# A change to a kernel

A Trainium2 kernel in raw Bass. Each change is traced through the code before it is run; then its result is given, and at the end why.

## The inputs

The reference program's inputs, by name, type and shape:

~~~text
x: float32 [2, 512, 128]
cond_1024: float32 [2, 128]
L0_cond_w_q: float32 [128, 128]
L0_cond_b_q: float32 [128]
L0_cond_w_k: float32 [128, 128]
L0_cond_b_k: float32 [128]
L0_cond_w_v: float32 [128, 128]
L0_cond_b_v: float32 [128]
L0_cond_w_o: float32 [128, 128]
L0_cond_b_o: float32 [128]
L0_cond_w_f1: float32 [128, 512]
L0_cond_b_f1: float32 [512]
L0_cond_w_f2: float32 [512, 128]
L0_cond_b_f2: float32 [128]
L0_cond_w_ada: float32 [128, 768]
L0_cond_b_ada: float32 [768]
L0_ffn_wqkv: float32 [2, 128, 1536]
L0_ffn_q_scale: float32 [2, 64]
L0_ffn_k_scale: float32 [2, 64]
L0_ffn_wo: float32 [2, 512, 128]
L0_ffn_ln_g: float32 [2, 128]
L0_ffn_ln_b: float32 [2, 128]
L0_ffn_w1: float32 [2, 128, 682]
L0_ffn_b1: float32 [2, 682]
L0_ffn_w2: float32 [2, 341, 128]
L0_ffn_b2: float32 [2, 128]
~~~

## The kernel

This version passes the check below. Parts that the changes do not touch are left out, as marked.

~~~python
import math
from contextlib import ExitStack
import concourse.bass as bass
from concourse import mybir
F32 = mybir.dt.float32
F16 = mybir.dt.float16
BF16 = mybir.dt.bfloat16
I32 = mybir.dt.int32
ALU = mybir.AluOpType
ACT = mybir.ActivationFunctionType
AXX = mybir.AxisListType.X
P = 128
EPS = 1e-7
MAX_TANH = 0.99998998641967773438
MAX_ARTANH = 0.5 * math.log((1 + MAX_TANH) / (1 - MAX_TANH))
EXP_SCALE_BITS = 12
RSQRT_MAGIC = 0x5F1FFFF9
RSQRT_C = (3 / 8) ** 0.2
RSQRT_MUL = -0.703952253 * RSQRT_C
RSQRT_ADD = 1.68191391 * RSQRT_C
SMALL_NORM = 1 / 32
SMALL_RATIO = math.atanh(SMALL_NORM) / SMALL_NORM
# ... lines 23 to 27 left out
):
    B, S, D = x.shape
    TB = S // P
    T = B * TB
    H, HD = 16, D // 16
    G = H // 4
    FF = w_f1.shape[1]
    FC = FF // P
    beta = lambda a, b: math.exp(math.lgamma(a) + math.lgamma(b) - math.lgamma(a + b))
    RATIO = beta(HD / 2, 0.5) / beta(D / 2, 0.5)
    DEPTH, _, QKV = wqkv.shape
    INNER = QKV // 3
    LD = q_scale.shape[1]
    LH = INNER // LD
    PAIRS = LH // 2
    WIN = P // 2
    NW = T * 2
    HID = w2.shape[1]
    HC = [(c, min(P, HID - c)) for c in range(0, HID, P)]
    NH = len(HC)
    QK_SCALE = 8.0
    with ExitStack() as ctx:
        def sb(name, shape, dt=F32):
            return ctx.enter_context(nc.sbuf_tensor(name, shape, dt))
        def sem(name):
            return ctx.enter_context(nc.semaphore(name))
        bank = ctx.enter_context(nc.psum_tensor("bank", [P, 8, 512], F32))
        def bk(i, n=512):
            return bank[:, i, 0:n]
        eye_f = sb("eye_f", [P, P])
        eye_h = sb("eye_h", [P, P], F16)
        eye_b = sb("eye_b", [P, P], BF16)
        shift_f = sb("shift_f", [P, 2, P])
        pick_f = sb("pick_f", [P, P])
        ones_col = sb("ones_col", [P, 1])
        mask_f = sb("mask_f", [P, 2, P])
        mask_b = sb("mask_b", [P, 2, P], BF16)
        cond_T = sb("cond_T", [P, B])
        b_f1_sb = sb("b_f1_sb", [P, FC])
        x_in = sb("x_in", [P, T, D])
        xr = sb("xr", [P, T, D])
        bn6 = sb("bn6", [P, T, 12])
        mean_var = sb("mean_var", [P, T, 2])
        sml = sb("sml", [P, 32, 8])
        root_l = sb("root_l", [P, 4 * LH])
        root_f = sb("root_f", [P, B, TB * 3 * (H + 1)])
        h_mod = sb("h_mod", [P, T, D])
        hT = sb("hT", [P, T * P])
        room_q = sb("room_q", [P, PAIRS * NW * P])
        room_k = sb("room_k", [P, PAIRS * B * (S + WIN)])
        room_v = sb("room_v", [P, 2 * T * LH * (LD + 1)])
        room_r = sb("room_r", [P, 12 * 512])
        room_s = sb("room_s", [P, 8 * 512])
        def carve(room):
            at = [0]
            def take(pattern, n, **sizes):
                a = room[:, at[0]:at[0] + n].rearrange(f"p ({pattern}) -> p {pattern}", **sizes)
                at[0] += n
                return a
            return take
        room_w = sb("room_w", [P, 4224])
        room_a = sb("room_a", [P, B * 6 * D + 512])
# ... lines 90 to 103 left out
        probs = take("r i n", 6 * 512, r=3, i=2)
        o_raw = take("n", 512)
        den_r = take("n", 512)
        o_T = take("g n", G * S, g=G)
        head_f = sb("head_f", [P, B, TB, 3 * H])
        all_f = sb("all_f", [P, B, TB, 3])
# ... lines 110 to 130 left out
        u_qkv = room_s[:, 0:T * 3 * D].rearrange("p (b t h d) -> p b t h d", b=B, t=TB, d=HD)
        q_blk = room_q[:, :].rearrange("p (b r w c) -> p b r w c", b=B, r=PAIRS, c=P)
        k_loc = room_k[:, :].rearrange("p (b r n) -> p b r n", b=B, r=PAIRS)
        v_loc = room_v[:, :].rearrange("p (b k t h d) -> p b k t h d", b=B, k=2, t=TB, d=LD + 1)
# ... lines 135 to 139 left out
        qk_sq = take("r n", 2 * 2 * INNER, r=2)
        wqkv_sb = sb("wqkv_sb", [P, QKV])
        wo_sb = sb("wo_sb", [P, 2, 2, D])
        w1_sb = sb("w1_sb", [P, 2 * HID])
        w2_sb = sb("w2_sb", [P, NH, D])
        b1_sb = sb("b1_sb", [P, DEPTH, 2, NH])
        b2_sb = sb("b2_sb", [P, DEPTH, D])
        ln_gb = sb("ln_gb", [P, 2, DEPTH])
        rope_l = sb("rope_l", [P, DEPTH, 4, TB, LD])
        scale_sb = room_m[:, 0:DEPTH * 4 * LD].rearrange("p (l k d) -> p l k d", l=DEPTH, k=4)
        hs_T = room_m[:, 0:B * (S + 1)].rearrange("p (b n) -> p b n", b=B)
        norm_sq = sb("norm_sq", [P, T, 2 * LH])
        norm_r = sb("norm_r", [P, T, 2 * LH])
        row_max = sb("row_max", [P, 2, PAIRS])
        o_den = sb("o_den", [P, 2, PAIRS])
        take = carve(room_w)
        s_rel = take("k r c", 2 * PAIRS * P, k=2, r=PAIRS)
        p_loc = take("k r c", 2 * PAIRS * P, k=2, r=PAIRS)
        pT_loc = take("k r c", 2 * PAIRS * P, k=2, r=PAIRS)
        oT_loc = take("k r a c", 2 * 4 * P, k=2, r=2, a=2)
        take = carve(room_a)
        gate_T = take("k n", NH * S, k=NH)
        o_loc = take("k r d", 2 * PAIRS * LD, k=2, r=PAIRS)
        ff_T = room_r[:, 0:B * NH * S].rearrange("p (b c n) -> p b c n", b=B, c=NH)
        names = """consts w_a_in x_in_s ffw_in lw_in eyes cond_rep_s ada_mm ada_used ada_s dve_step act_step
        kpad_0 kpad_1 zero_s
        scores_mm probs_s pv_mm oraw_s den_mm oT_s wo_mm a_s
        h2_s h2T_mm h2T_s z_mm z_s zsq_mm z2_mm z2_used x2_s out_s tanh_in_0 tanh_in_1 tanh_s_0 tanh_s_1 ln_num_0 ln_num_1 ln_num_all ln_den_0 ln_den_1 ln_den_all
        rope_in room_0 room_1 rope_s lwt lw_qkv lw_wo lw_ff lT_mm lT_s lqk_mm lqk_s lv_mm lv_s lsq_s lred_s lc_s lx_s lrot_s lqkT_mm lqkT_s
        ls_mm lmax_s lrel_s lp_s lpT_mm lpT_s lpv_mm lo_s loT_mm loT_s lwo_mm lx1_s lsh_mm lhn_s lhT_mm lhT_s
        la_mm lg_mm lgate_s lff_s lf2_mm lx2_s""".split()
        for b in range(B):
            names += [f"{n}_{b}" for n in "hmod hT_mm hT qkv_mm u usq usum split qkT_mm qkT".split()]
        q = {n: sem(n) for n in names}
        kpad_s = [q["kpad_0"], q["kpad_1"]]
        NB = NW // B
        pre_bank = lambda b: 6 - 2 * b
        post_bank = lambda b: 6 if b == 0 else 0
        PLACES = (0.0, 0.65), (0.7, 1.7), (1.0, 1.7)
        Z = 29 + 1.25 * FC
        NS = G * TB * 2
        LENGTH = dict(pre=14 + 2 * TB, att=NS + 5, post=Z + 16, rope=TB + 4, win=NB + 5, feed=NH + 6)
        def spread(part, kind, a=0.0, b=1.0):
            here = end = step = 0.0
            for y in part:
                if y is None:
                    here = min(here + step, end)
                elif isinstance(y, tuple):
                    here, end, step = y[0], y[1], (y[1] - y[0]) / y[2]
                else:
                    here, end, step = y, y, 0.0
                yield a + (b - a) * here / LENGTH[kind]
        def one_after_another(*parts):
            for part in parts:
                yield from part
        def together(*parts):
            live = [[next(part), k, part] for k, part in enumerate(parts)]
            while live:
                first = min(live, key=lambda p: p[:2])
                at = next(first[2], None)
                if at is None:
                    live.remove(first)
                else:
                    first[0] = at
        def schedule(pre, att, post, rope_part, windows, feed):
            together(spread(pre(0), "pre"), spread(pre(1), "pre", 0.03, 1.03))
            together(spread(att(0), "att"))
            together(spread(att(1), "att", *PLACES[0]), spread(post(0), "post"), spread(post(1), "post", *PLACES[1]),
                     spread(rope_part(0, 0), "rope", *PLACES[2]))
            together(spread(windows(0, 0), "win"), spread(rope_part(0, 1), "rope"))
            for l in range(DEPTH - 1):
                for b in range(B):
                    together(spread(windows(l + b, 1 - b), "win"),
                             one_after_another(spread(feed(l, b), "feed", 0.0, 0.5), spread(rope_part(l + 1, b), "rope", 0.5, 1.0)))
            together(spread(windows(DEPTH - 1, 1), "win"), spread(feed(DEPTH - 1, 0), "feed"))
            together(spread(feed(DEPTH - 1, 1), "feed"))
        block = ctx.enter_context(nc.Block())
        @block.sync
        def _(sp):
            row = lambda a, n: a.rearrange("(o n) -> o n", o=1).to_broadcast([P, n])
            sp.dma_start(x_in[:, :, :], x.rearrange("b (t p) d -> p (b t) d", p=P)).then_inc(q["x_in_s"], 16)
            sp.dma_start(eye_f[:, :], eye).then_inc(q["consts"], 16)
            sp.dma_start(shift_f[:, :, :], shift.rearrange("k p m -> p k m")).then_inc(q["consts"], 16)
            sp.dma_start(pick_f[:, :], denom_pick).then_inc(q["consts"], 16)
            sp.dma_start(mask_f[:, :, :], masks.rearrange("k p m -> p k m")).then_inc(q["consts"], 16)
            sp.dma_start(cond_T[:, :], cond_1024).then_inc(q["consts"], 16)
            sp.dma_start(w_ada_sb[:, :], w_ada).then_inc(q["w_a_in"], 16)
            sp.dma_start(b_ada_sb[:, :], row(b_ada, 6 * D)).then_inc(q["w_a_in"], 16)
            for i, (w, b) in enumerate(((w_q, b_q), (w_k, b_k), (w_v, b_v))):
                sp.dma_start(w_qkv_sb[:, i * D:(i + 1) * D], w).then_inc(q["w_a_in"], 16)
                sp.dma_start(b_qkv_sb[:, i * D:(i + 1) * D], row(b, D)).then_inc(q["w_a_in"], 16)
            sp.wait_ge(q["zero_s"], 3)
            for j in range(4):
                sp.dma_start(w_o_sb[32 * j:32 * j + HD, :, :],
                             w_o.rearrange("(g j d) n -> j d g n", g=G, j=4)[j]).then_inc(q["ffw_in"], 16)
# ... lines 235 to 269 left out
                for j in range(4):
                    r = slice(32 * j, 32 * j + 32)
                    sp.dma_start(k_pad[r, b, :, j, :], k_T[r, :, b * S:(b + 1) * S]).then_inc(kpad_s[b], 16)
            for l in range(1, DEPTH):
                layer_weights(l)
            sp.wait_ge(q["lx2_s"], 1 + B * DEPTH)
            sp.dma_start(out.rearrange("b (t p) d -> p (b t) d", p=P), xr[:, :, :]).then_inc(q["out_s"], 16)
            sp.wait_ge(q["out_s"], 16)
        @block.gpsimd
        def _(pool):
            nc.gpsimd.memset(v_aug[:, :, :, :], 0.0).then_inc(q["zero_s"], 1)
            nc.gpsimd.memset(w_o_sb[:, :, :], 0.0).then_inc(q["zero_s"], 1)
            pool.wait_ge(q["zero_s"], 2)
            nc.gpsimd.memset(v_aug[:, :, :, HD:HD + 1], 1.0).then_inc(q["zero_s"], 1)
            nc.gpsimd.memset(k_pad[:, :, :, :, :].rearrange("p b g j t -> p (b g j t)").bitcast(I32), 0).then_inc(q["zero_s"], 1)
            pool.wait_ge(q["rope_in"], 16 * (1 + 6 * DEPTH))
            for l in range(DEPTH):
                for k in range(4):
                    nc.gpsimd.tensor_tensor(rope_l[:, l, k, :, :], rope_l[:, DEPTH - 1, k, :, :],
                                            scale_sb[:, l, k, :].unsqueeze(1).to_broadcast([P, TB, LD]), ALU.mult).then_inc(q["rope_s"], 1)
            def zeros(b):
                done = q[f"room_{b}"]
                nc.gpsimd.memset(k_loc[:, b, :, 0:WIN], 0.0).then_inc(done, 1)
                nc.gpsimd.memset(v_loc[:, b, 0, 0, :, 0:LD], 0.0).then_inc(done, 1)
                nc.gpsimd.memset(v_loc[:, b, :, :, :, LD:LD + 1], 1.0).then_inc(done, 1)
                pool.wait_ge(done, 4)
                nc.gpsimd.memset(hs_T[P // 2:P, b, 0:1], 0.0).then_inc(done, 1)
            pool.wait_ge(q["scores_mm"], NS)
            nc.gpsimd.memset(q_blk[:, 0], 0.0).then_inc(q["room_0"], 1)
            pool.wait_ge(q["oT_s"], B * G)
            zeros(0)
            pool.wait_ge(q["wo_mm"], B)
            for l in range(DEPTH):
                for n in range(T):
                    i = l * T + n
                    if i == TB:
                        pool.wait_ge(q["x2_s"], B)
                        nc.gpsimd.memset(q_blk[:, 1], 0.0).then_inc(q["room_1"], 1)
                        zeros(1)
                    pool.wait_ge(q["lqk_s"], 2 * (i + 1))
                    if i >= 2:
                        pool.wait_ge(q["lx_s"], i - 1)
                    for k in range(2):
                        pool_src = qk_raw[:, i % 2, k * INNER:(k + 1) * INNER].rearrange("p (h a d) -> p h a d", h=LH, a=2)
                        last = nc.gpsimd.tensor_tensor(
                            qk_cross[:, i % 2, k * INNER:(k + 1) * INNER].rearrange("p (h a d) -> p h a d", h=LH, a=2),
                            pool_src[:, :, ::-1, :],
                            rope_l[:, l, 2 + k, n % TB, :].rearrange("p (a d) -> p a d", a=2).unsqueeze(1)
                            .to_broadcast([P, LH, 2, LD // 2]), ALU.mult)
                    last.then_inc(q["lc_s"], 1)
        @block.tensor
        def _(pe):
            pe.wait_ge(q["consts"], 80)
            pe.wait_ge(q["eyes"], 1)
            pe.wait_ge(q["w_a_in"], 16 * 8)
            def transpose_mod(b, dst):
                for t in range(TB):
                    last = nc.tensor.transpose(bank[:, dst, t * P:(t + 1) * P], h_mod[:, b * TB + t, :], eye_f[:, :])
                return last
            def pre(b):
                lo = pre_bank(b)
                if b == 0:
                    yield 0
                    for c in range(B):
                        pe.wait_ge(q["cond_rep_s"], c + 1)
                        for half in range(2):
                            last = nc.tensor.matmul(bk(2 * c + half, 3 * D), cond_rep[:, c, :],
                                                    w_ada_sb[:, half * 3 * D:(half + 1) * 3 * D], start=True, stop=True)
                        last.then_inc(q["ada_mm"], 1)
                yield 4
                pe.wait_ge(q[f"hmod_{b}"], 1)
                transpose_mod(b, lo).then_inc(q[f"hT_mm_{b}"], 1)
                for t in range(TB):
                    yield 5 + t
                    n = b * TB + t
                    if t == 0:
                        pe.wait_ge(q[f"hT_{b}"], 1)
                    if t >= 2:
                        pe.wait_ge(q[f"u_{b}"], t - 1)
                    nc.tensor.matmul(bk(lo + 1 - t % 2, 3 * D), hT[:, n * P:(n + 1) * P], w_qkv_sb[:, :],
                                     start=True, stop=True).then_inc(q[f"qkv_mm_{b}"], 1)
                for t in range(TB):
                    yield 14 + 2 * t
                    pe.wait_ge(q[f"split_{b}"], t + 1)
                    if t >= 2:
                        pe.wait_ge(q[f"qkT_{b}"], 2 * (t - 1))
                    dst = bank[:, lo + t % 2, :].bitcast(F16)
                    for i, sp_t in enumerate((q_split, k_split)):
                        for g in range(G):
                            c = (i * G + g) * P
                            last = nc.tensor.transpose(dst[:, c:c + P],
                                                       sp_t[:, b, 4 * g:4 * g + 4, :, :].rearrange("p a b c -> p (a b c)"),
                                                       eye_h[:, :])
                    last.then_inc(q[f"qkT_mm_{b}"], 1)
            steps = [(g, kt, hp) for g in range(G) for kt in range(TB) for hp in range(2)]
            def scores(b, i):
                g, kt, hp = steps[i]
                n = b * NS + i
                if i == 0:
                    pe.wait_ge(q["ada_s"], B)
# ... lines 370 to 374 left out
                for i in range(2):
                    j = 2 * hp + i
                    last = nc.tensor.matmul(bk(2 * (n % 2) + i), k_pad[:, b, g, j, kt * P:(kt + 1) * P],
                                            q_T[:, g, b * S:(b + 1) * S], start=True, stop=True)
                last.then_inc(q["scores_mm"], 1)
            def weigh(b, i):
                g, kt, hp = steps[i]
                n = b * NS + i
                bg = b * G + g
                pe.wait_ge(q["probs_s"], n + 1)
                if kt == 0 and hp == 0 and bg >= 2:
                    pe.wait_ge(q["oT_s"], bg - 1)
                for i in range(2):
                    j = 2 * hp + i
# ... lines 389 to 391 left out
                last.then_inc(q["pv_mm"], 1)
            def att(b):
                per = TB * 2
                for i in range(NS + 5):
                    yield i
                    if i < NS:
                        scores(b, i)
                    if 2 <= i < NS + 2:
                        weigh(b, i - 2)
                    if i >= per + 4 and (i - 4) % per == 0:
                        bg = b * G + (i - 4) // per - 1
                        pe.wait_ge(q["oraw_s"], bg + 1)
                        nc.tensor.matmul(bk(4 + bg % 2), pick_f[:, :], o_raw[:, :], start=True, stop=True).then_inc(q["den_mm"], 1)
            def post(b):
                lo = post_bank(b)
                for t in range(TB):
                    yield t
                    if t == 0:
                        pe.wait_ge(q["oT_s"], G * (b + 1))
                        pe.wait_ge(q["ffw_in"], 16 * 9)
                    for g in range(G):
                        last = nc.tensor.matmul(bank[:, lo, t * P:(t + 1) * P], o_T[:, g, t * P:(t + 1) * P],
                                                w_o_sb[:, g, :], start=(g == 0), stop=(g == G - 1))
                last.then_inc(q["wo_mm"], 1)
                yield 28
                pe.wait_ge(q["h2_s"], b + 1)
                transpose_mod(b, lo + 1).then_inc(q["h2T_mm"], 1)
                for c in range(FC):
                    yield 29 + 1.25 * c
                    n = b * FC + c
                    if c == 0:
                        pe.wait_ge(q["h2T_s"], b + 1)
                    if c >= 2:
                        pe.wait_ge(q["z_s"], 2 * (n - 1))
                    nc.tensor.matmul(bk(lo + c % 2), w_f1_sb[:, c * P:(c + 1) * P], hT[:, b * S:(b + 1) * S],
                                     start=True, stop=True).then_inc(q["z_mm"], 1)
                yield Z
                pe.wait_ge(q["z_s"], 2 * FC * (b + 1))
                for t in range(TB):
                    for c in range(FC):
                        last = nc.tensor.matmul(bank[:, lo, t:t + 1], z_sq[b][:, c, t * P:(t + 1) * P], ones_col[:, :],
                                                start=(c == 0), stop=(c == FC - 1))
                last.then_inc(q["zsq_mm"], 1)
                for t in range(TB):
                    yield Z + 1 + 0.8 * t
                    for c in range(FC):
                        last = nc.tensor.matmul(bank[:, lo + 1, t * P:(t + 1) * P], z_T[b][:, c, t * P:(t + 1) * P],
                                                w_f2_sb[:, c, :], start=(c == 0), stop=(c == FC - 1))
                last.then_inc(q["z2_mm"], 1)
            def rope_part(l, b):
                m = l * B + b
                yield 0
                if m == 0:
                    pe.wait_ge(q["lwt"], 16 * (DEPTH + 3))
                else:
                    pe.wait_ge(q["lqkT_s"], m * TB)
                    pe.wait_ge(q["lv_s"], m * TB)
                if b == 0:
                    pe.wait_ge(q["lw_qkv"], 16 * (l + 1))
                pe.wait_ge(q["x2_s"], b + 1) if l == 0 else pe.wait_ge(q["lx2_s"], m - B + 1)
                for t in range(TB):
                    last = nc.tensor.transpose(bank[:, 7, t * P:(t + 1) * P], xr[:, b * TB + t, :], eye_f[:, :])
                last.then_inc(q["lT_mm"], 1)
                for t in range(TB + 3):
                    i = m * TB + t
                    if t < TB:
                        for k in range(2):
                            yield 1 + t + k / 3
                            if t == 0 and k == 0:
                                pe.wait_ge(q["lT_s"], m + 1)
                            if i >= 1:
                                pe.wait_ge(q["lsq_s"], 2 * i + k - 1)
                            if t >= 4:
                                pe.wait_ge(q["lqkT_s"], i - 3)
                            nc.tensor.matmul(bk(5 + k), hs_T[:, b, t * P:(t + 1) * P],
                                             wqkv_sb[:, k * INNER:(k + 1) * INNER], start=True, stop=True).then_inc(q["lqk_mm"], 1)
                        yield 1 + t + 2 / 3
                        if i >= 1:
                            pe.wait_ge(q["lv_s"], i)
                        nc.tensor.matmul(bk(7), hs_T[:, b, t * P:(t + 1) * P], wqkv_sb[:, 2 * INNER:],
                                         start=True, stop=True).then_inc(q["lv_mm"], 1)
                    if t >= 3:
                        yield 1 + t + 0.9
                        i = m * TB + t - 3
                        pe.wait_ge(q["lrot_s"], i + 1)
                        pe.wait_ge(q["lsq_s"], 2 * (m * TB + min(t, TB - 1) + 1))
                        if i >= 1:
                            pe.wait_ge(q["lqkT_s"], i)
                        for c in range(2 * PAIRS):
                            last = nc.tensor.transpose(bank[:, 5 + c // PAIRS, (c % PAIRS) * P:(c % PAIRS + 1) * P],
                                                       qk_rot[:, i % 4, c * P:(c + 1) * P], eye_f[:, :])
                        last.then_inc(q["lqkT_mm"], 1)
# ... lines 484 to 588 left out
        def _(act):
# ... lines 590 to 595 left out
            def tanh(b, step):
                tiles = slice(b * TB, (b + 1) * TB)
                act.wait_ge(q[f"tanh_in_{b}"], step)
                nc.scalar.activation(sml[:, 9, tiles], sml[:, 8, tiles], ACT.Tanh).then_inc(q[f"tanh_s_{b}"], 1)
            def pre(b):
                if b == 0:
                    yield 0
                    logs("all", slice(0, T))
                lo = pre_bank(b)
                yield 4
                act.wait_ge(q[f"hT_mm_{b}"], 1)
                nc.scalar.activation(hT[:, b * S:(b + 1) * S], bk(lo), ACT.Copy).then_inc(q[f"hT_{b}"], 1)
                for t in range(TB):
                    yield 5 + t
                    act.wait_ge(q[f"u_{b}"], t + 1)
                    if t >= 2:
                        act.wait_ge(q[f"usum_{b}"], t - 1)
                    nc.scalar.activation(sq[:, b, t % 2, :], u_qkv[:, b, t, :, :].rearrange("p h d -> p (h d)"),
                                         ACT.Square).then_inc(q[f"usq_{b}"], 1)
                for t in range(TB):
                    yield 14 + 2 * t
                    n = b * TB + t
                    act.wait_ge(q[f"qkT_mm_{b}"], t + 1)
                    src = bank[:, lo + t % 2, :].bitcast(F16).rearrange("p (i g t) -> p i g t", i=2, g=G)
                    nc.scalar.activation(q_T[:, :, n * P:(n + 1) * P], src[:, 0, :, :], ACT.Copy).then_inc(q[f"qkT_{b}"], 1)
                    nc.scalar.activation(k_T[:, :, n * P:(n + 1) * P], src[:, 1, :, :], ACT.Copy).then_inc(q[f"qkT_{b}"], 1)
            def att(b):
                for i in range(NS):
                    yield i
                    n = b * NS + i
                    act.wait_ge(q["scores_mm"], n + 1)
                    if n >= 3:
                        act.wait_ge(q["pv_mm"], n - 2)
                    nc.scalar.activation(probs[:, n % 3, :, :], bank[:, 2 * (n % 2):2 * (n % 2) + 2, :], ACT.Exp,
                                         scale=2.0 ** (-2 * EXP_SCALE_BITS) / math.sqrt(HD)).then_inc(q["probs_s"], 1)
            def post(b):
                yield 5
                act.wait_ge(q["wo_mm"], b + 1)
                nc.scalar.activation(a_sb[:, b, :, :].rearrange("p t d -> p (t d)"), bk(post_bank(b)), ACT.Copy).then_inc(q["a_s"], 1)
                yield 11
                tanh(b, 1)
                yield 19
                logs(b, slice(b * TB, (b + 1) * TB))
                yield 28
                act.wait_ge(q["h2T_mm"], b + 1)
                nc.scalar.activation(hT[:, b * S:(b + 1) * S], bk(post_bank(b) + 1), ACT.Copy).then_inc(q["h2T_s"], 1)
                for c in range(FC):
                    yield 29 + 1.25 * c
                    n = b * FC + c
                    act.wait_ge(q["z_mm"], n + 1)
                    nc.scalar.activation(z_T[b][:, c, :], bk(post_bank(b) + c % 2), ACT.Identity, bias=b_f1_sb[:, c:c + 1]).then_inc(q["z_s"], 1)
                    nc.scalar.activation(z_sq[b][:, c, :], bk(post_bank(b) + c % 2), ACT.Square, bias=b_f1_sb[:, c:c + 1]).then_inc(q["z_s"], 1)
                yield Z + 12
                tanh(b, 2)
            def rope_part(l, b):
                m = l * B + b
                yield 0
                if l == 0:
                    act.wait_ge(q[f"room_{b}"], 5)
                act.wait_ge(q["lT_mm"], m + 1)
                nc.scalar.activation(hs_T[0:Hf, b, 0:S], bank[0:Hf, 7, :], ACT.Copy)
                nc.scalar.activation(hs_T[Hf:P, b, 1:S + 1], bank[Hf:P, 7, :], ACT.Copy).then_inc(q["lT_s"], 1)
                for t in range(TB + 3):
                    i = m * TB + t
                    if t < TB:
                        for k in range(2):
                            yield 1 + t + k / 3
                            if i >= 2 and k == 0:
                                act.wait_ge(q["lx_s"], i - 1)
                                act.wait_ge(q["lred_s"], i - 1)
                            act.wait_ge(q["lqk_mm"], 2 * i + k + 1)
                            part = slice(k * INNER, (k + 1) * INNER)
                            nc.scalar.activation(qk_raw[:, i % 2, part], bk(5 + k), ACT.Copy).then_inc(q["lqk_s"], 1)
                            nc.scalar.activation(qk_sq[:, i % 2, part], bk(5 + k), ACT.Square).then_inc(q["lsq_s"], 1)
                        yield 1 + t + 2 / 3
                        act.wait_ge(q["lv_mm"], i + 1)
                        vs = bk(7).rearrange("p (h d) -> p h d", d=LD)
                        nc.scalar.activation(v_loc[:, b, 1, t, :, 0:LD], vs, ACT.Copy)
                        if t < TB - 1:
                            nc.scalar.activation(v_loc[WIN:P, b, 0, t + 1, :, 0:LD], vs[WIN:P], ACT.Copy)
                        nc.scalar.activation(v_loc[0:WIN, b, 0, t, :, 0:LD], vs[0:WIN], ACT.Copy).then_inc(q["lv_s"], 1)
                    if t >= 3:
                        yield 1 + t + 0.9
                        i, t3 = i - 3, t - 3
                        act.wait_ge(q["lqkT_mm"], i + 1)
                        qs = bk(5).rearrange("p (r w c) -> p r w c", r=PAIRS, w=2)
                        nc.scalar.activation(q_blk[0:Hf, b, :, 2 * t3:2 * t3 + 2, 0:WIN], qs[0:Hf], ACT.Copy)
                        nc.scalar.activation(q_blk[Hf:P, b, :, 2 * t3:2 * t3 + 2, WIN:P], qs[Hf:P], ACT.Copy)
                        nc.scalar.activation(k_loc[:, b, :, WIN + t3 * P:WIN + (t3 + 1) * P],
                                             bk(6).rearrange("p (r c) -> p r c", r=PAIRS), ACT.Copy).then_inc(q["lqkT_s"], 1)
            def windows(l, b):
                m = l * B + b
                for w in range(NB + 3):
                    if w < NB:
                        yield w
                        j = m * NB + w
                        act.wait_ge(q["lrel_s"], j + 1)
                        if j >= 2:
                            act.wait_ge(q["lpT_mm"], j - 1)
                        to = p_loc[:, j % 2, :, :].rearrange("p r (k c) -> p r k c", k=2)
                        if w % 2 == 0:
                            to = to[:, :, ::-1, :]
                        nc.scalar.activation(to, s_rel[:, j % 2, :, :].rearrange("p r (k c) -> p r k c", k=2), ACT.Exp,
                                             scale=QK_SCALE).then_inc(q["lp_s"], 1)
                    if 1 <= w <= NB:
                        yield w + 0.3
                        j = m * NB + w - 1
                        act.wait_ge(q["lpT_mm"], j + 1)
                        if j >= 2:
                            act.wait_ge(q["lpv_mm"], j - 1)
                        nc.scalar.activation(pT_loc[:, j % 2, :, :].rearrange("p r c -> p (r c)"), bk(2), ACT.Copy).then_inc(q["lpT_s"], 1)
                    if 3 <= w:
                        yield w + 0.8
                        j = m * NB + w - 3
                        i = j // 2
                        act.wait_ge(q["loT_mm"], j + 1)
                        if i >= 2:
                            act.wait_ge(q["lwo_mm"], i - 1)
                        nc.scalar.activation(oT_loc[:, i % 2, :, :, (j % 2) * WIN:(j % 2 + 1) * WIN],
                                             bk(4, 2 * P).rearrange("p (r a c) -> p r a c", r=2, a=2), ACT.Copy).then_inc(q["loT_s"], 1)
            def feed(l, b):
                m = l * B + b
                yield 3
                act.wait_ge(q["lhT_mm"], m + 1)
                nc.scalar.activation(hT[:, b * S:(b + 1) * S], bk(6), ACT.Identity, scale=ln_gb[:, 0, l:l + 1],
                                     bias=ln_gb[:, 1, l:l + 1]).then_inc(q["lhT_s"], 1)
                yield 5
                if m:
                    act.wait_ge(q["lff_s"], m * NH)
                for c, (c0, cn) in enumerate(HC):
                    act.wait_ge(q["lg_mm"], m * NH + c + 1)
                    nc.scalar.activation(gate_T[0:cn, c, :], bank[0:cn, 5 + c, :], ACT.Gelu,
                                         bias=b1_sb[0:cn, l, 1, c:c + 1]).then_inc(q["lgate_s"], 1)
            schedule(pre, att, post, rope_part, windows, feed)
        @block.vector
        def _(dve):
            chain = [0]
            v = nc.vector
            def link(ins):
                chain[0] += 1
                here = chain[0]
                ins.then_inc(q["dve_step"], 1)
                yield
                dve.wait_ge(q["dve_step"], here)
            def publish(ins, sem, value):
                ins.then_inc(sem, 1)
                yield
                dve.wait_ge(sem, value)
            def tt(o, a, b, op):
                yield from link(v.tensor_tensor(o, a, b, op))
            def ts(o, a, s1, op0, s2=None, op1=ALU.bypass):
                yield from link(v.tensor_scalar(o, a, s1, s2, op0, op1))
            def stt(o, a, sc, b, op0, op1):
                yield from link(v.scalar_tensor_tensor(o, a, sc, b, op0, op1))
            def rsqrt(*roots):
                for o, a, f in roots:
                    last = v.tensor_scalar(o.bitcast(I32), a.bitcast(I32), -0.5, float(RSQRT_MAGIC), ALU.mult, ALU.add)
                yield from link(last)
                for add in (RSQRT_ADD, None):
                    for o, a, f in roots:
                        last = v.tensor_tensor(f, o, o, ALU.mult)
                    yield from link(last)
                    for o, a, f in roots:
                        if add:
                            last = v.scalar_tensor_tensor(f, f, RSQRT_MUL, a, ALU.mult, ALU.mult)
                        else:
                            last = v.tensor_tensor(f, f, a, ALU.mult)
                    yield from link(last)
                    if add is None:
                        for o, a, f in roots:
                            last = v.scalar_tensor_tensor(f, f, -10 / 3 * RSQRT_C ** 2, f, ALU.add, ALU.mult)
                        yield from link(last)
                    for o, a, f in roots:
                        last = v.scalar_tensor_tensor(o, f, add or 5 * RSQRT_C ** 4, o, ALU.add, ALU.mult)
                    yield from link(last)
            dve.wait_ge(q["consts"], 80)
            v.tensor_copy(eye_h[:, :], eye_f[:, :])
            v.tensor_copy(eye_b[:, :], eye_f[:, :])
            v.tensor_copy(mask_b[:, :, :], mask_f[:, :, :])
            v.memset(ones_col[:, :], 1.0).then_inc(q["eyes"], 1)
            dve.wait_ge(q["eyes"], 1)
            for b in range(B):
                v.tensor_copy(cond_rep[:, b, :], cond_T[:, b:b + 1].to_broadcast([P, P])).then_inc(q["cond_rep_s"], 1)
            def moments(src, t0, n):
                for t in range(t0, t0 + n):
                    last = v.bn_stats(bn6[:, t, 0:6], src[:, t, :])
                yield from link(last)
                for t in range(t0, t0 + n):
                    last = v.bn_aggr(mean_var[:, t, :], bn6[:, t, 0:6])
                yield from link(last)
            def inverse_std(which, t0, n, half=0, end=0):
                mean, var = mean_var[:, t0:t0 + n, 0], mean_var[:, t0:t0 + n, 1]
                r = lambda k: sml[:, k, t0:t0 + n]
                f = root_f[:, t0 // TB, 0:n]
                yield from tt(r(1), mean, mean, ALU.mult)
                yield from tt(r(1), r(1), var, ALU.add)
                yield from ts(r(1), r(1), float(D), ALU.mult, EPS * EPS, ALU.max)
                yield from rsqrt((r(4), r(1), f))
                yield from stt(r(5), r(1), 1.0, r(4), ALU.mult, ALU.mult)
                yield half, end, 20
                v.tensor_scalar(r(0), r(5), SMALL_NORM, MAX_TANH, ALU.max, ALU.min).then_inc(q[f"ln_num_{which}"], 1)
                dve.wait_ge(q[f"ln_num_{which}"], 1)
                yield from ts(r(6), r(1), SMALL_NORM ** 2, ALU.min)
                yield from stt(r(6), r(6), 3.75, r(6), ALU.add, ALU.mult)
                K = 2 * SMALL_RATIO
                yield from ts(r(6), r(6), -4 / 45 * K, ALU.mult, K, ALU.add)
                yield from tt(r(6), r(6), r(0), ALU.mult)
                dve.wait_ge(q[f"ln_den_{which}"], 1)
                yield from tt(r(5), r(2), r(3), ALU.subtract)
                yield from link(v.reciprocal(r(4), r(5)))
                yield from tt(r(6), r(6), r(4), ALU.mult)
                yield from stt(r(6), r(6), 1e-6, r(6), ALU.mult, ALU.mult)
                yield from tt(r(6), r(6), var, ALU.add)
                yield from rsqrt((r(5), r(6), f))
            def modulate(src, b, k_scale_row, k_shift_row, done=None):
                for t in range(TB):
                    last = v.tensor_scalar(h_mod[:, b * TB + t, :], src[:, b * TB + t, :], mean_var[:, b * TB + t, 0:1],
                                           sml[:, 5, b * TB + t:b * TB + t + 1], ALU.subtract, ALU.mult)
                yield from link(last)
                hb = h_mod[:, b * TB:(b + 1) * TB, :]
                wide = lambda k: ada[:, b, k, :].unsqueeze(1).to_broadcast([P, TB, D])
                yield from tt(hb, hb, wide(k_scale_row), ALU.mult)
                yield from link(v.tensor_tensor(hb, hb, wide(k_shift_row), ALU.add))
                tiles = slice(b * TB, (b + 1) * TB)
                for t in range(b * TB, (b + 1) * TB):
                    last = v.tensor_tensor_reduce(out=junk[:, b, t % TB, :], in0=h_mod[:, t, :], in1=h_mod[:, t, :],
                                                  scale=1.0, scalar=0.0, op0=ALU.mult, op1=ALU.add,
                                                  accum_out=sml[:, 6, t:t + 1])
                yield from link(last)
                yield from ts(sml[:, 6, tiles], sml[:, 6, tiles], EPS * EPS, ALU.max)
                yield from rsqrt((sml[:, 7, tiles], sml[:, 6, tiles], root_f[:, b, 0:TB]))
                last = v.tensor_scalar(sml[:, 7, tiles], sml[:, 7, tiles], MAX_ARTANH, 1.0, ALU.mult, ALU.min)
                if done is None:
                    yield from link(last)
                else:
                    yield from publish(last, done, 1)
            def sum_squares(b, t):
                dve.wait_ge(q[f"usq_{b}"], t + 1)
                v.tensor_reduce(head_sq[:, b, t, :], sq[:, b, t % 2, :].rearrange("p (h d) -> p h d", d=HD),
                                AXX, ALU.add).then_inc(q[f"usum_{b}"], 1)
            def pre(b):
                if b == 0:
# ... lines 838 to 842 left out
                    for c in range(B):
                        dve.wait_ge(q["ada_mm"], c + 1)
                        for half in range(2):
                            last = v.tensor_tensor(ada[:, c, 3 * half:3 * half + 3, :].rearrange("p k d -> p (k d)"),
                                                   bk(2 * c + half, 3 * D), b_ada_sb[:, half * 3 * D:(half + 1) * 3 * D], ALU.add)
                        yield from link(last)
                        for k in (1, 4):
                            last = v.tensor_scalar(ada[:, c, k, :], ada[:, c, k, :], 1.0, None, ALU.add)
# ... lines 851 to 854 left out
                for t in range(TB):
                    yield 5 + t
                    dve.wait_ge(q[f"qkv_mm_{b}"], t + 1)
                    v.scalar_tensor_tensor(u_qkv[:, b, t, :, :].rearrange("p h d -> p (h d)"), bk(pre_bank(b) + 1 - t % 2, 3 * D),
                                           sml[:, 7, b * TB + t:b * TB + t + 1], b_qkv_sb[:, :], ALU.mult, ALU.add).then_inc(q[f"u_{b}"], 1)
                    if t:
# ... lines 861 to 865 left out
                flat = lambda a: a[:, b, :, :].rearrange("p t h -> p (t h)")
                yield from link(v.tensor_reduce(all_sq[:, b, :, :].rearrange("p t i -> p (t i)"),
                                     head_sq[:, b, :, :].rearrange("p t (i h) -> p (t i) h", h=H), AXX, ALU.add))
                v.tensor_scalar(flat(head_sq), flat(head_sq), EPS * EPS, None, ALU.max)
# ... lines 870 to 874 left out
                hf = head_f[:, b, :, :].rearrange("p t (i h) -> p (t i) h", h=H)
                yield from tt(hf, hf, all_f[:, b, :, :].rearrange("p t i -> p (t i)").unsqueeze(2).to_broadcast([P, TB * 3, H]), ALU.min)
                v.tensor_scalar(head_f[:, b, :, 0:2 * H], head_f[:, b, :, 0:2 * H], 2.0 ** EXP_SCALE_BITS, None, ALU.mult)
                yield from ts(head_f[:, b, :, 2 * H:3 * H], head_f[:, b, :, 2 * H:3 * H], 1.0 / RATIO, ALU.mult)
                if b == 0:
                    dve.wait_ge(q["zero_s"], 3)
                for t in range(TB):
                    yield 13 + 2 * t, 14 + 2 * t, 3
                    n = b * TB + t
                    v.tensor_tensor(v_aug[:, n, :, 0:HD], u_qkv[:, b, t, 2 * H:3 * H, :],
                                    head_f[:, b, t, 2 * H:3 * H].unsqueeze(2).to_broadcast([P, H, HD]), ALU.mult)
                    if t >= 1:
                        dve.wait_ge(q[f"qkT_mm_{b}"], t)
                    qf, kf = qk_f[:, b, 0:H, :], qk_f[:, b, H:2 * H, :]
                    qs, ks = q_split[:, b, :, :, :], k_split[:, b, :, :, :]
                    yield from tt(qk_f[:, b, :, :], u_qkv[:, b, t, 0:2 * H, :],
                       head_f[:, b, t, 0:2 * H].unsqueeze(2).to_broadcast([P, 2 * H, HD]), ALU.mult)
                    twice = lambda a: a.unsqueeze(2).to_broadcast([P, H, 2, HD])
                    v.tensor_copy(qs[:, :, 0:2, :], twice(qf))
                    yield from link(v.tensor_copy(ks[:, :, 0:3:2, :], twice(kf)))
                    v.tensor_tensor(qs[:, :, 2:4, :], twice(qf), qs[:, :, 0:2, :], ALU.subtract)
                    v.tensor_tensor(ks[:, :, 1:4:2, :], twice(kf), ks[:, :, 0:3:2, :], ALU.subtract).then_inc(q[f"split_{b}"], 1)
            def att(b):
                per = TB * 2
                for g in range(G):
                    bg = b * G + g
                    yield per * (g + 1) + 1
                    dve.wait_ge(q["pv_mm"], (bg + 1) * per)
                    v.tensor_copy(o_raw[:, :], bk(4 + bg % 2)).then_inc(q["oraw_s"], 1)
                    yield per * (g + 1) + 4
                    dve.wait_ge(q["den_mm"], bg + 1)
                    yield from link(v.reciprocal(den_r[:, :], bk(4 + bg % 2)))
                    if b >= 1 and g == 0:
                        dve.wait_ge(q["wo_mm"], b)
                    yield from publish(v.tensor_tensor(o_T[:, g, :], o_raw[:, :], den_r[:, :], ALU.mult), q["oT_s"], bg + 1)
            def mobius_step(b, k_gate, x_old, x_new, step, half, end, done=None):
                r = lambda k: sml[:, k, b * TB:(b + 1) * TB]
                w = w_sb[b]
                gate = ada[:, b, k_gate, :].unsqueeze(1).to_broadcast([P, TB, D])
                yield from tt(w[:, :, :], a_sb[:, b, :, :], gate, ALU.mult)
                for t in range(TB):
                    xt = x_old[:, b * TB + t, :]
                    for i, (k, l, m) in enumerate(((10, a_sb[:, b, t, :], a_sb[:, b, t, :]), (11, w[:, t, :], w[:, t, :]),
                                    (12, xt, w[:, t, :]), (13, xt, xt))):
                        last = v.tensor_tensor_reduce(out=junk[:, b, 4 * t + i, :], in0=l, in1=m, scale=1.0, scalar=0.0,
                                                      op0=ALU.mult, op1=ALU.add, accum_out=sml[:, k, b * TB + t:b * TB + t + 1])
                yield from link(last)
                two = lambda k: sml[:, k:k + 2, b * TB:(b + 1) * TB]
                yield from ts(two(14), two(10), EPS * EPS, ALU.max)
                yield from rsqrt((two(16), two(14), root_f[:, b, 0:2 * TB].rearrange("p (k t) -> p k t", k=2)))
                v.tensor_scalar(r(19), r(13), -1.0, 1.0, ALU.mult, ALU.add)
                v.tensor_scalar(r(18), r(16), MAX_ARTANH, 1.0, ALU.mult, ALU.min)
                yield from tt(r(11), r(15), r(17), ALU.mult)
                yield half
                v.tensor_tensor(r(8), r(11), r(18), ALU.mult).then_inc(q[f"tanh_in_{b}"], 1)
                yield half, end, 9
                dve.wait_ge(q[f"tanh_s_{b}"], step)
                v.tensor_tensor(r(15), r(9), r(17), ALU.mult)
                yield from tt(r(11), r(9), r(9), ALU.mult)
                v.scalar_tensor_tensor(r(12), r(12), 2.0, r(15), ALU.mult, ALU.mult)
                yield from tt(r(17), r(13), r(11), ALU.mult)
                v.scalar_tensor_tensor(r(17), r(12), 1.0, r(17), ALU.add, ALU.add)
                v.scalar_tensor_tensor(r(16), r(12), 1.0, r(11), ALU.add, ALU.add)
                yield from tt(r(13), r(19), r(15), ALU.mult)
                yield from ts(r(14), r(17), EPS, ALU.max)
                yield from link(v.reciprocal(r(18), r(14)))
                v.tensor_tensor(r(12), r(16), r(18), ALU.mult)
                yield from tt(r(13), r(13), r(18), ALU.mult)
                for t in range(TB):
                    last = v.tensor_scalar(w[:, t, :], w[:, t, :], sml[:, 13, b * TB + t:b * TB + t + 1], None, ALU.mult)
                yield from link(last)
                for t in range(TB):
                    last = v.scalar_tensor_tensor(x_new[:, b * TB + t, :], x_old[:, b * TB + t, :], sml[:, 12, b * TB + t:b * TB + t + 1],
                                                  w[:, t, :], ALU.mult, ALU.add)
                if done is None:
                    yield from link(last)
                else:
                    yield from publish(last, done, b + 1)
            def post(b):
                yield 5, 11, 13
                dve.wait_ge(q["rope_s"], 4 * DEPTH)
                dve.wait_ge(q["a_s"], b + 1)
                yield from mobius_step(b, 2, x_in, x_mid, 1, 11, 15)
                yield 15, 19, 14
                yield from moments(x_mid, b * TB, TB)
                yield from inverse_std(b, b * TB, TB, 19, 28)
                yield from modulate(x_mid, b, 4, 3)
                for t in range(TB):
                    last = v.tensor_scalar(h_mod[:, b * TB + t, :], h_mod[:, b * TB + t, :], sml[:, 7, b * TB + t:b * TB + t + 1], None, ALU.mult)
                last.then_inc(q["h2_s"], 1)
                yield Z, Z + 4, 10
                dve.wait_ge(q["ffw_in"], 16 * 9)
                dve.wait_ge(q["zsq_mm"], b + 1)
                tiles = slice(b * TB, (b + 1) * TB)
                yield from ts(sml[:, 6, tiles], bank[:, post_bank(b), 0:TB], EPS * EPS, ALU.max)
                yield from rsqrt((sml[:, 7, tiles], sml[:, 6, tiles], root_f[:, b, 0:TB]))
                yield from ts(sml[:, 7, tiles], sml[:, 7, tiles], MAX_ARTANH, ALU.mult, 1.0, ALU.min)
                yield Z + 4, Z + 12, 14
                dve.wait_ge(q["z2_mm"], b + 1)
                for t in range(TB):
                    last = v.scalar_tensor_tensor(a_sb[:, b, t, :], bank[:, post_bank(b) + 1, t * P:(t + 1) * P], sml[:, 7, b * TB + t:b * TB + t + 1],
                                                  b_f2_sb[:, :], ALU.mult, ALU.add)
                yield from publish(last, q["z2_used"], b + 1)
                yield from mobius_step(b, 5, x_mid, xr, 2, Z + 12, Z + 16, q["x2_s"])
            def rope_part(l, b):
                m = l * B + b
                for u in range(TB // 2):
                    for t in (2 * u, 2 * u + 1):
                        yield 1 + t + 1 / 3, 2 + t, 4
                        n = b * TB + t
                        i = m * TB + t
                        if m == 0 and t == 0:
                            dve.wait_ge(q["x2_s"], 1)
                        dve.wait_ge(q["lsq_s"], 2 * (i + 1))
                        v.tensor_reduce(norm_sq[:, n, :], qk_sq[:, i % 2, :].rearrange("p (h d) -> p h d", d=LD),
                                        AXX, ALU.add).then_inc(q["lred_s"], 1)
                        yield
                        if i >= 4:
                            dve.wait_ge(q["lqkT_mm"], i - 3)
                        for k in range(2):
                            last = v.tensor_tensor(qk_rot[:, i % 4, k * INNER:(k + 1) * INNER].rearrange("p (h d) -> p h d", d=LD),
                                                   qk_raw[:, i % 2, k * INNER:(k + 1) * INNER].rearrange("p (h d) -> p h d", d=LD),
                                                   rope_l[:, l, k, t, :].unsqueeze(1).to_broadcast([P, LH, LD]), ALU.mult)
                        yield from link(last)
                        dve.wait_ge(q["lc_s"], i + 1)
                        yield from publish(v.tensor_tensor(qk_rot[:, i % 4, :], qk_rot[:, i % 4, :], qk_cross[:, i % 2, :], ALU.add), q["lx_s"], i + 1)
                    yield 3 + 2 * u, 3 + 2 * u + 0.9, 13
                    dve.wait_ge(q["lred_s"], m * TB + 2 * u + 2)
                    pair = lambda a: a[:, b * TB + 2 * u:b * TB + 2 * u + 2, :].rearrange("p t h -> p (t h)")
                    yield from ts(pair(norm_sq), pair(norm_sq), 1e-24, ALU.max)
                    yield from rsqrt((pair(norm_r), pair(norm_sq), root_l[:, :]))
                    for t in (2 * u, 2 * u + 1):
                        i = m * TB + t
                        to = qk_rot[:, i % 4, :].rearrange("p (h d) -> p h d", d=LD)
                        yield from publish(v.tensor_tensor(to, to, norm_r[:, b * TB + t, :].unsqueeze(2).to_broadcast([P, 2 * LH, LD]), ALU.mult),
                                           q["lrot_s"], i + 1)
            def windows(l, b):
                m = l * B + b
                for w in range(NB + 5):
                    if w < NB:
                        yield w
                        j = m * NB + w
                        dve.wait_ge(q["ls_mm"], j + 1)
                        S4 = bk(j % 2).rearrange("p (r c) -> p r c", r=PAIRS)
                        yield from link(v.tensor_reduce(row_max[:, j % 2, :], S4, AXX, ALU.max))
                        if j >= 2:
                            dve.wait_ge(q["lp_s"], j - 1)
                        v.tensor_tensor(s_rel[:, j % 2, :, :], S4, row_max[:, j % 2, :].unsqueeze(2).to_broadcast([P, PAIRS, P]),
                                        ALU.subtract).then_inc(q["lrel_s"], 1)
                    if w >= 6 and w % 2 == 0:
                        yield w
                        i = m * TB + (w - 6) // 2
                        n = b * TB + (w - 6) // 2
                        dve.wait_ge(q["lwo_mm"], i + 1)
                        v.tensor_tensor(xr[:, n, :], xr[:, n, :], bank[:, 4, 2 * P:3 * P], ALU.add).then_inc(q["lx1_s"], 1)
                    if 3 <= w <= NB + 2:
                        yield w + 0.3
                        j = m * NB + w - 3
                        dve.wait_ge(q["lpv_mm"], j + 1)
                        O4 = bk(3, PAIRS * (LD + 1)).rearrange("p (r d) -> p r d", r=PAIRS)
                        if j >= 2:
                            dve.wait_ge(q["loT_mm"], j - 1)
                        yield from link(v.reciprocal(o_den[:, j % 2, :], O4[:, :, LD]))
                        v.tensor_tensor(o_loc[:, j % 2, :, :], O4[:, :, 0:LD], o_den[:, j % 2, :].unsqueeze(2).to_broadcast([P, PAIRS, LD]),
                                        ALU.mult).then_inc(q["lo_s"], 1)
# ... lines 1040 to 1078 left out
_INS = ['x', 'cond_1024', 'L0_cond_w_q', 'L0_cond_b_q', 'L0_cond_w_k', 'L0_cond_b_k', 'L0_cond_w_v', 'L0_cond_b_v',
# ... lines 1080 to 1110 left out
def kernel(**inputs):
# ... lines 1112 to 1128 left out
    for name, a in values.items():
        a = _np.ascontiguousarray(a)
        arrays[f"in_{name}"] = a
        args.append(nc.dram_tensor(f"in_{name}", a.shape, _mybir.dt.from_np(a.dtype), kind="ExternalInput").ap())
    args.append(nc.dram_tensor("out_0", shape, _mybir.dt.float32, kind="ExternalOutput").ap())
# ... lines 1134 to 1137 left out
~~~

## The check

Each version is built for the chip and then run in the instruction-level simulator with its race detector on. The run must end, and the outputs must be finite and agree with the reference within bounds. A version can fail by a data race, a semaphore race, a deadlock, NaN or inf, wrong values, a read of memory that it has not written, or a refusal by the build. The simulator fills memory that was never written with NaN and refuses most reads of bytes that still belong to an earlier tile.

## Change 1, to the kernel above

~~~diff
--- before.py
+++ after.py
@@ -59,6 +59,7 @@
         eye_b = sb("eye_b", [P, P], BF16)
         shift_f = sb("shift_f", [P, 2, P])
         pick_f = sb("pick_f", [P, P])
+        minus_one = sb("minus_one", [P, 1])
         ones_col = sb("ones_col", [P, 1])
         mask_f = sb("mask_f", [P, 2, P])
         mask_b = sb("mask_b", [P, 2, P], BF16)
@@ -164,7 +165,7 @@
         names = """consts w_a_in x_in_s ffw_in lw_in eyes cond_rep_s ada_mm ada_used ada_s dve_step act_step
         kpad_0 kpad_1 zero_s
         scores_mm probs_s pv_mm oraw_s den_mm oT_s wo_mm a_s
-        h2_s h2T_mm h2T_s z_mm z_s zsq_mm z2_mm z2_used x2_s out_s tanh_in_0 tanh_in_1 tanh_s_0 tanh_s_1 ln_num_0 ln_num_1 ln_num_all ln_den_0 ln_den_1 ln_den_all
+        h2_s h2T_mm h2T_s z_mm z_s zsq_mm z2_mm z2_used x2_s out_s root_in root_s tanh_in_0 tanh_in_1 tanh_s_0 tanh_s_1 ln_num_0 ln_num_1 ln_num_all ln_den_0 ln_den_1 ln_den_all
         rope_in room_0 room_1 rope_s lwt lw_qkv lw_wo lw_ff lT_mm lT_s lqk_mm lqk_s lv_mm lv_s lsq_s lred_s lc_s lx_s lrot_s lqkT_mm lqkT_s
         ls_mm lmax_s lrel_s lp_s lpT_mm lpT_s lpv_mm lo_s loT_mm loT_s lwo_mm lx1_s lsh_mm lhn_s lhT_mm lhT_s
         la_mm lg_mm lgate_s lff_s lf2_mm lx2_s""".split()
@@ -294,9 +295,15 @@
                 nc.gpsimd.memset(v_loc[:, b, :, :, :, LD:LD + 1], 1.0).then_inc(done, 1)
                 pool.wait_ge(done, 4)
                 nc.gpsimd.memset(hs_T[P // 2:P, b, 0:1], 0.0).then_inc(done, 1)
-            pool.wait_ge(q["scores_mm"], NS)
-            nc.gpsimd.memset(q_blk[:, 0], 0.0).then_inc(q["room_0"], 1)
-            pool.wait_ge(q["oT_s"], B * G)
+            for bg in range(B * G):
+                if bg == G:
+                    pool.wait_ge(q["scores_mm"], NS)
+                    nc.gpsimd.memset(q_blk[:, 0], 0.0).then_inc(q["room_0"], 1)
+                    pool.wait_ge(q["wo_mm"], 1)
+                pool.wait_ge(q["den_mm"], bg + 1)
+                nc.gpsimd.tensor_tensor(den_r[:, :], bk(4 + bg % 2), minus_one[:, 0:1].to_broadcast([P, 512]), ALU.pow).then_inc(q["root_s"], 1)
+                pool.wait_ge(q["root_s"], bg + 1)
+                nc.gpsimd.tensor_tensor(o_T[:, bg % G, :], o_raw[:, :], den_r[:, :], ALU.mult).then_inc(q["oT_s"], 1)
             zeros(0)
             pool.wait_ge(q["wo_mm"], B)
             for l in range(DEPTH):
@@ -772,6 +779,7 @@
             v.tensor_copy(eye_h[:, :], eye_f[:, :])
             v.tensor_copy(eye_b[:, :], eye_f[:, :])
             v.tensor_copy(mask_b[:, :, :], mask_f[:, :, :])
+            v.memset(minus_one[:, :], -1.0)
             v.memset(ones_col[:, :], 1.0).then_inc(q["eyes"], 1)
             dve.wait_ge(q["eyes"], 1)
             for b in range(B):
@@ -901,12 +909,6 @@
                     yield per * (g + 1) + 1
                     dve.wait_ge(q["pv_mm"], (bg + 1) * per)
                     v.tensor_copy(o_raw[:, :], bk(4 + bg % 2)).then_inc(q["oraw_s"], 1)
-                    yield per * (g + 1) + 4
-                    dve.wait_ge(q["den_mm"], bg + 1)
-                    yield from link(v.reciprocal(den_r[:, :], bk(4 + bg % 2)))
-                    if b >= 1 and g == 0:
-                        dve.wait_ge(q["wo_mm"], b)
-                    yield from publish(v.tensor_tensor(o_T[:, g, :], o_raw[:, :], den_r[:, :], ALU.mult), q["oT_s"], bg + 1)
             def mobius_step(b, k_gate, x_old, x_new, step, half, end, done=None):
                 r = lambda k: sml[:, k, b * TB:(b + 1) * TB]
                 w = w_sb[b]
~~~

### Trace

1. The diff, hunk by hunk.
- Hunk 1 adds the SBUF tensor `minus_one`, `[P, 1]` F32.
- Hunk 2 adds the semaphores `root_in` and `root_s`.
- Hunk 3 replaces the Pool waits on `scores_mm` and `oT_s` by a loop over `bg` in 0..7. It reads PSUM banks 4 and 5 through `bk(4 + bg % 2)`, writes `den_r` and `o_T`, and increments `root_s` and `oT_s`. The `q_blk[:, 0]` memset moves to `bg == G`.
- Hunk 4 adds `v.memset(minus_one[:, :], -1.0)` before the `ones_col` memset.
- Hunk 5 removes from the Vector `att` the wait on `den_mm`, the reciprocal, the wait on `wo_mm` and the multiply that published `oT_s`.

2. Hunk 1, space. The tensor adds 4 bytes per partition of data, and some padding at most. The growth is small and the total cannot be formed, because lines 90 to 103 and others are left out. No sum is made.

3. Hunk 2, names. `root_s` is incremented by the Pool `pow` and awaited by the Pool queue. `root_in` is never incremented or awaited, so it is idle. Is the semaphore count in reach of the 256 on the core, of which some are reserved? The `names` string holds about 90 names before the change, plus 10 for each of two `b`, so about 110 to 115. Two more fit.

4. Hunk 4, the writer of `minus_one`. The Vector memset stands before `v.memset(ones_col[:, :], 1.0).then_inc(q["eyes"], 1)`. The only Pool reader is the `pow`, after `pool.wait_ge(q["den_mm"], bg + 1)`. `den_mm` comes from Tensor, which waited `pe.wait_ge(q["eyes"], 1)` at its start. The increment sits on the later Vector instruction, and the Vector queue is strict FIFO. The same pattern carries `eye_h` and `mask_b` to other engines. The bytes are written under that name before the first read, and the value is -1.0 in every partition.

5. Hunk 3, operands of the first new instruction:
`nc.gpsimd.tensor_tensor(den_r[:, :], bk(4 + bg % 2), minus_one[:, 0:1].to_broadcast([P, 512]), ALU.pow)`.
Where does each operand live? `den_r = take("n", 512)` is carved out of an SBUF room, and `minus_one` is SBUF. `bk(i, n=512)` returns `bank[:, i, 0:n]`, and `bank` is `ctx.enter_context(nc.psum_tensor("bank", [P, 8, 512], F32))`. So in0 is PSUM bank 4 for bg = 0, bank 5 for bg = 1, and so on up to bank 5 for bg = 7. The engine is Pool. The Trainium skill's page "PSUM — Partial Sum Buffer" says GpSimd has neither a read nor a write port on PSUM, and that any GpSimd operation with a PSUM operand fails the back end's verifier with "GPSIMD Instructions cannot access PSUM". Nothing in the line copies the bank to SBUF first. The operand breaks a hardware rule for its engine on every one of the 8 trips, from the first.

6. Did any Pool instruction of the passing code touch PSUM, which would show a tolerance? The printed Pool block has memsets of `v_aug`, `w_o_sb`, `k_pad`, `q_blk`, `k_loc`, `v_loc` and `hs_T`, and `tensor_tensor` over `rope_l`, `scale_sb`, `qk_raw` and `qk_cross`. Where their declarations are printed they are SBUF. The passing code keeps Pool off the banks, and the removed `v.reciprocal(den_r[:, :], bk(4 + bg % 2))` was on Vector, which may read PSUM.

7. The second new instruction, `nc.gpsimd.tensor_tensor(o_T[:, bg % G, :], o_raw[:, :], den_r[:, :], ALU.mult)`, has three SBUF operands. The wait `pool.wait_ge(q["root_s"], bg + 1)` covers its read of `den_r`. At bg = 0 the value is 1, at bg = 4 it is 5, at bg = 7 it is 8, one increment per trip. That count agrees.

8. Is `o_raw` safe now that Vector no longer does the multiply? For bg = 1 Vector waits `dve.wait_ge(q["pv_mm"], (bg + 1) * per)` and then overwrites `o_raw`. `per` is 2·TB; with S = TB·P and banks of 512 columns holding S, TB = 4 and `per` = 8. Before the change, the Vector queue had published `oT_s` for bg = 0 ahead of this copy. After it, does `pv_mm` ≥ 16 imply that Pool finished its read for bg = 0? In `weigh`, the wait is `if kt == 0 and hp == 0 and bg >= 2: pe.wait_ge(q["oT_s"], bg - 1)`. For bg = 1 that does not apply, so no `oT_s` wait stands between Pool's multiply of bg = 0 and `pv_mm` = 16. At bg = 2 the wait is `oT_s` ≥ 1, which covers only bg = 0, while the copy for bg = 2 must not pass the Pool read of bg = 1. Tensor's own wait on `oraw_s` for `den_mm` orders the Vector copy before the matmul, not Pool's read before the next copy. The printed lines show no edge there, so the overwrite of `o_raw` is unordered with Pool's read. A race detector that reached this point would have it to report.

9. The `o_T` reuse: for b = 1 the old code waited `wo_mm` ≥ 1 at g = 0. The new loop waits `pool.wait_ge(q["wo_mm"], 1)` at bg == G. Could it block? Tensor issues `post(0)` in the third `together`, beside `att(1)`. It waits `oT_s` ≥ G = 4, which Pool's trips 0 to 3 give before the `wo_mm` wait. `att(1)` at bg = 6 wants `oT_s` ≥ 5, and `post(0)` starts at place 0.0, long before. No cycle appears.

10. The `q_blk[:, 0]` memset: its guard `pool.wait_ge(q["scores_mm"], NS)` is kept, and `room_0` still gets one increment there, then four from `zeros(0)`. `zeros(0)` used to follow `oT_s` ≥ 8. Now Pool produces that eighth increment in its last trip with no wait on `oT_s` behind it. The bytes of `room_k` and `room_v` that `zeros(0)` overwrites are likely read by Tensor matmuls alone, and `den_mm` ≥ 8 follows the last `pv_mm`, so those reads are closed by that chain. Whether `zeros(0)` overlays `o_raw` or `den_r` depends on lines 90 to 103, which are left out; `lines 389 to 391` of `weigh` are left out as well.

11. Is `ALU.pow` in a Pool `tensor_tensor` allowed by itself? The Trainium skill does not say. The verdict does not need it.

12. Weighing. Two faults were found: the PSUM operand of a Pool instruction, certain and present in the instruction stream itself, and the unordered `o_raw` overwrite, which can only be met once the program runs. The check builds each version before it simulates, so the refusal of the operand is met first. The forecast is that the build refuses the kernel at the GpSimd `pow` reading bank 4; the race on `o_raw` ranks second if the build were to let it through.

Verdict before the run: the build refuses it (chance of passing: 2 in 100).

### Result

The version was refused by the build.

~~~text
ValueError: I-146 (InstTensorTensor): ins[0], tensor 'bank', is in PSUM, which the Pool engine (nc.gpsimd) cannot read or write, and the compiler refuses it. Issue this instruction on nc.vector or nc.scalar, or give it a tensor in SBUF
  line 1136, in kernel: adaln_ffn_kernel(nc, *args)
  line 279, in adaln_ffn_kernel: @block.gpsimd
  line 304, in _: nc.gpsimd.tensor_tensor(den_r[:, :], bk(4 + bg % 2), minus_one[:, 0:1].to_broadcast([P, 512]), ALU.pow).then_inc(q["root_s"], 1)
~~~

## Trying a fix

Step 5 found this fault: I-146 at line 304 is the Pool `pow`, and its ins[0], tensor 'bank', is `bk(4 + bg % 2)` in PSUM. Vector must copy the bank into `den_r` and signal `root_in`. Step 8's `o_raw` race is closed by a Vector wait on `oT_s`.

~~~diff
--- before.py
+++ after.py
@@ -301,6 +301,6 @@
                     nc.gpsimd.memset(q_blk[:, 0], 0.0).then_inc(q["room_0"], 1)
                     pool.wait_ge(q["wo_mm"], 1)
-                pool.wait_ge(q["den_mm"], bg + 1)
-                nc.gpsimd.tensor_tensor(den_r[:, :], bk(4 + bg % 2), minus_one[:, 0:1].to_broadcast([P, 512]), ALU.pow).then_inc(q["root_s"], 1)
+                pool.wait_ge(q["root_in"], bg + 1)
+                nc.gpsimd.tensor_tensor(den_r[:, :], den_r[:, :], minus_one[:, 0:1].to_broadcast([P, 512]), ALU.pow).then_inc(q["root_s"], 1)
                 pool.wait_ge(q["root_s"], bg + 1)
                 nc.gpsimd.tensor_tensor(o_T[:, bg % G, :], o_raw[:, :], den_r[:, :], ALU.mult).then_inc(q["oT_s"], 1)
@@ -909,5 +909,10 @@
                     yield per * (g + 1) + 1
                     dve.wait_ge(q["pv_mm"], (bg + 1) * per)
+                    if bg >= 1:
+                        dve.wait_ge(q["oT_s"], bg)
                     v.tensor_copy(o_raw[:, :], bk(4 + bg % 2)).then_inc(q["oraw_s"], 1)
+                    yield per * (g + 1) + 4
+                    dve.wait_ge(q["den_mm"], bg + 1)
+                    v.tensor_copy(den_r[:, :], bk(4 + bg % 2)).then_inc(q["root_in"], 1)
             def mobius_step(b, k_gate, x_old, x_new, step, half, end, done=None):
                 r = lambda k: sml[:, k, b * TB:(b + 1) * TB]
~~~

Pool now reads only SBUF, and `root_in` ≥ bg + 1 covers its read of `den_r`. The wait `oT_s` ≥ bg keeps Vector from overwriting `o_raw` or `den_r` before Pool's previous multiply. Tensor reuses a bank only after `oT_s`, which now follows the copy. The remaining risks are a deadlock through Pool's earlier wait on `rope_in`, whose DMA lines are left out, and the accuracy of `pow`; both look small. Chance of passing: 84 in 100.

The patched version passed the check.

The run confirms the repair as a whole, in the simulator only; the patched version was not run on a chip. The patch cures the fault and keeps the reciprocal and multiply on Pool. It gives up Pool's direct read of the bank and adds a Vector copy. The `oT_s` wait gives up the overlap of the next copy with Pool's multiply; no run tested it alone. ScalarE could also do the bank copy. The `rope_in` risk rested on left-out lines and did not show.

## Why change 1 failed

The rule that decides the case is that Pool has no path to PSUM, for reads or writes. The Trainium skill's page "PSUM — Partial Sum Buffer" says so. The builder checks each operand's memory against its engine, so neither counts nor order matter. Before the change, the denominators were read out of the bank by `v.reciprocal`, and Vector may read PSUM.

On a chip. The build refuses this version, so no program exists and nothing reaches a chip.

The trace in hindsight. Step 5 decided it, by following `bk` to `psum_tensor` and naming the engine. Step 3 miscounts: "about 110 to 115" semaphores should be 106, from 86 names in the string plus 20; two more make 108, so its conclusion stands.

Step 8's second fault, the unordered overwrite of `o_raw`, was never met by a run, since the build refused the failing version first. In the kernel before the change, Vector's wait for its own `oT_s` kept the next copy behind the multiply. The patched version restores that order with a wait on Pool's `oT_s`, which protects `den_r` as well.

Step 10 rests on left-out lines for the room layout and assumes who reads `room_k` and `room_v`. Step 11 left `ALU.pow` on Pool open; the patched version built with it and its outputs agreed within the bounds, in the simulator.

To carry over. When an instruction is moved to Pool from another engine, or written there anew, follow each of its operands through its helper to its allocation. One that resolves to `psum_tensor` is refused at build, whatever the semaphores say. For a moved instruction, then look for the order that the old engine's own queue and waits gave to shared buffers, and supply it again across the engines.
